# Delta phase: PSUM banks redistributed between the exponential and the convolution, and the delta store's completion tracked per chunk

A Trainium2 kernel in raw Bass, reviewed for correctness before it was run.

## The reference

~~~python
import numpy as np
import jax
import jax.numpy as jnp
def _softmax(x, axis=-1):
    return jax.nn.softmax(x, axis=axis)
def _gelu(x):
    return jax.nn.gelu(x, approximate=True)
def _silu(x):
    return jax.nn.silu(x)
def _sigmoid(x):
    return jax.nn.sigmoid(x)
def _layernorm(x, axis=-1, eps=1e-5):
    m = jnp.mean(x, axis=axis, keepdims=True)
    v = jnp.var(x, axis=axis, keepdims=True)
    return (x - m) / jnp.sqrt(v + eps)
def _scatter_add(tgt, idx, src, axis=0):
    return tgt.at[idx].add(src)
def _segment_sum(src, seg, n):
    return jax.ops.segment_sum(src, seg, n)
kernel_name = 'mk_conv_attn_hybrid_d2_conv_nchw256_356722'
def setup_inputs(seed: int = 0):
    np.random.seed(seed)
    _w = jnp.asarray
    def _rec_inputs():
        import jax
        import jax.numpy as jnp
        _gk = jax.random.key(seed)
        x = -0.0009438 + 1 * jax.random.normal(jax.random.fold_in(_gk, 1), (2, 256, 48, 48), jnp.float32)
        return x
    x = _rec_inputs()
    def _L0_conv_setup():
        import jax, jax.numpy as jnp
        import numpy as np
        def _ln(x, g, b, eps=1e-05):
            m = jnp.mean(x, -1, keepdims=True)
            xc = x - m
            v = jnp.mean(xc * xc, -1, keepdims=True)
            return xc * jax.lax.rsqrt(v + eps) * g + b
        def _ss2d(x, in_W, conv_W, conv_b, x_proj_W, dt_W, dt_b, A_logs, Ds, og, ob, out_W):
            B, H, Wd, _ = x.shape
            Di = in_W.shape[1]
            K = x_proj_W.shape[0]
            R = dt_W.shape[2]
            N = (x_proj_W.shape[1] - R) // 2
            x = x @ in_W
            x = x.transpose(0, 3, 1, 2)
            x = jax.lax.conv_general_dilated(x, conv_W, (1, 1), 'SAME', feature_group_count=Di, dimension_numbers=('NCHW', 'OIHW', 'NCHW'))
            x = jax.nn.silu(x + conv_b[None, :, None, None])
            L = H * Wd
            x0 = x.reshape(B, Di, L)
            x1 = x.transpose(0, 1, 3, 2).reshape(B, Di, L)
            xs = jnp.stack([x0, x1, x0[..., ::-1], x1[..., ::-1]], 1)
            dbl = jnp.einsum('bkdl,kcd->bkcl', xs, x_proj_W)
            dts, Bmat, Cmat = jnp.split(dbl, [R, R + N], axis=2)
            delta = jax.nn.softplus(jnp.einsum('bkrl,kdr->bkdl', dts, dt_W) + dt_b[None, :, :, None])
            A = -jnp.exp(A_logs).reshape(K, Di, N)
            d_t = delta.transpose(3, 0, 1, 2)
            u_t = xs.transpose(3, 0, 1, 2)
            B_t = Bmat.transpose(3, 0, 1, 2)
            C_t = Cmat.transpose(3, 0, 1, 2)
            def step(h, inp):
                d, u, Bv, Cv = inp
                dA = jnp.exp(d[..., None] * A)
                h = h * dA + (d * u)[..., None] * Bv[:, :, None, :]
                return (h, jnp.einsum('bkdn,bkn->bkd', h, Cv))
            h0 = jnp.zeros((B, K, Di, N), x.dtype)
            _, ys = jax.lax.scan(step, h0, (d_t, u_t, B_t, C_t))
            ys = ys.transpose(1, 2, 3, 0)
            ys = ys + xs * Ds.reshape(1, K, Di, 1)
            y = ys[:, 0] + ys[:, 2, :, ::-1]
            y2 = ys[:, 1] + ys[:, 3, :, ::-1]
            y = y + y2.reshape(B, Di, Wd, H).transpose(0, 1, 3, 2).reshape(B, Di, L)
            y = y.reshape(B, Di, H, Wd).transpose(0, 2, 3, 1)
            y = _ln(y, og, ob)
            return y @ out_W
        def _pvm(x, ln_g, ln_b, skip_scale, proj_W, proj_b, in_W, conv_W, conv_b, x_proj_W, dt_W, dt_b, A_logs, Ds, onorm_g, onorm_b, out_W):
            x = x.transpose(0, 2, 3, 1)
            xn = _ln(x, ln_g, ln_b)
            branches = jnp.split(xn, 4, axis=3)
            outs = [_ss2d(xi, in_W, conv_W, conv_b, x_proj_W, dt_W, dt_b, A_logs, Ds, onorm_g, onorm_b, out_W) + skip_scale * xi for xi in branches]
            y = jnp.concatenate(outs, -1)
            y = _ln(y, ln_g, ln_b)
            y = y @ proj_W + proj_b
            return y.transpose(0, 3, 1, 2)
        key = jax.random.key(seed)
        ks = jax.random.split(key, 16)
        B, C, H, W = (2, 256, 48, 48)
        Dm, Di, R, N, K, Co = (C // 4, C // 2, 4, 16, 4, 256)
        dt = jax.random.uniform(ks[10], (K, Di), minval=0.001, maxval=0.1)
        return {'x': jax.random.normal(ks[0], (B, C, H, W), jnp.float32), 'ln_g': jnp.ones((C,), jnp.float32), 'ln_b': jnp.zeros((C,), jnp.float32), 'skip_scale': jnp.ones((1,), jnp.float32), 'proj_W': jax.random.normal(ks[1], (C, Co), jnp.float32) * C ** (-0.5), 'proj_b': jnp.zeros((Co,), jnp.float32), 'in_W': jax.random.normal(ks[2], (Dm, Di), jnp.float32) * Dm ** (-0.5), 'conv_W': jax.random.normal(ks[3], (Di, 1, 3, 3), jnp.float32) * 0.2, 'conv_b': jax.random.normal(ks[4], (Di,), jnp.float32) * 0.02, 'x_proj_W': jax.random.normal(ks[5], (K, R + 2 * N, Di), jnp.float32) * Di ** (-0.5), 'dt_W': jax.random.normal(ks[6], (K, Di, R), jnp.float32) * R ** (-0.5), 'dt_b': dt + jnp.log(-jnp.expm1(-dt)), 'A_logs': jnp.log(jnp.tile(jnp.arange(1, N + 1, dtype=jnp.float32), (K * Di, 1))), 'Ds': jnp.ones((K * Di,), jnp.float32), 'onorm_g': jnp.ones((Di,), jnp.float32), 'onorm_b': jnp.zeros((Di,), jnp.float32), 'out_W': jax.random.normal(ks[7], (Di, Dm), jnp.float32) * Di ** (-0.5)}
    _L0_conv_all = _L0_conv_setup()
    _L0_conv_in = {k: v for k, v in _L0_conv_all.items() if k in ('ln_g', 'ln_b', 'skip_scale', 'proj_W', 'proj_b', 'in_W', 'conv_W', 'conv_b', 'x_proj_W', 'dt_W', 'dt_b', 'A_logs', 'Ds', 'onorm_g', 'onorm_b', 'out_W', )}
    del _L0_conv_all
    def _L1_attn_setup():
        import jax, jax.numpy as jnp
        import numpy as np
        TEMPERATURE = 1.0
        W_BLEND = 0.8
        EPS = 1e-12
        def _l2norm(x):
            n = jnp.sqrt(jnp.sum(x * x, axis=-1, keepdims=True))
            return x / jnp.maximum(n, EPS)
        key = jax.random.key(seed)
        feats = jax.random.normal(key, (4, 2048, 256), dtype=jnp.float32)
        return {'feats': feats}
    _L1_attn_all = _L1_attn_setup()
    _L1_attn_in = {k: v for k, v in _L1_attn_all.items() if k in ()}
    del _L1_attn_all
    def _L1_ffn_setup():
        import jax, jax.numpy as jnp
        import numpy as np
        B, T, D, H, E = (16, 4096, 256, 512, 8)
        key = jax.random.key(seed)
        ks = jax.random.split(key, 5)
        x = jax.random.normal(ks[0], (B, T, D), dtype=jnp.float32)
        gate_w = jax.random.normal(ks[1], (D, E), dtype=jnp.float32) * 0.02
        gate_b = jnp.zeros((E,), dtype=jnp.float32)
        W1 = jax.random.normal(ks[2], (E, D, H), dtype=jnp.float32) * 0.02
        b1 = jnp.zeros((E, H), dtype=jnp.float32)
        W2 = jax.random.normal(ks[3], (E, H, D), dtype=jnp.float32) * 0.02
        b2 = jnp.zeros((E, D), dtype=jnp.float32)
        return {'x': x, 'gate_w': gate_w, 'gate_b': gate_b, 'W1': W1, 'b1': b1, 'W2': W2, 'b2': b2}
    _L1_ffn_all = _L1_ffn_setup()
    _L1_ffn_in = {k: v for k, v in _L1_ffn_all.items() if k in ('gate_w', 'gate_b', 'W1', 'b1', 'W2', 'b2', )}
    del _L1_ffn_all
    return {
        "x": x,
        "L0_conv_ln_g": _L0_conv_in["ln_g"],
        "L0_conv_ln_b": _L0_conv_in["ln_b"],
        "L0_conv_skip_scale": _L0_conv_in["skip_scale"],
        "L0_conv_proj_W": _L0_conv_in["proj_W"],
        "L0_conv_proj_b": _L0_conv_in["proj_b"],
        "L0_conv_in_W": _L0_conv_in["in_W"],
        "L0_conv_conv_W": _L0_conv_in["conv_W"],
        "L0_conv_conv_b": _L0_conv_in["conv_b"],
        "L0_conv_x_proj_W": _L0_conv_in["x_proj_W"],
        "L0_conv_dt_W": _L0_conv_in["dt_W"],
        "L0_conv_dt_b": _L0_conv_in["dt_b"],
        "L0_conv_A_logs": _L0_conv_in["A_logs"],
        "L0_conv_Ds": _L0_conv_in["Ds"],
        "L0_conv_onorm_g": _L0_conv_in["onorm_g"],
        "L0_conv_onorm_b": _L0_conv_in["onorm_b"],
        "L0_conv_out_W": _L0_conv_in["out_W"],
        "L1_ffn_gate_w": _L1_ffn_in["gate_w"],
        "L1_ffn_gate_b": _L1_ffn_in["gate_b"],
        "L1_ffn_W1": _L1_ffn_in["W1"],
        "L1_ffn_b1": _L1_ffn_in["b1"],
        "L1_ffn_W2": _L1_ffn_in["W2"],
        "L1_ffn_b2": _L1_ffn_in["b2"],
    }
def reference(x, L0_conv_ln_g, L0_conv_ln_b, L0_conv_skip_scale, L0_conv_proj_W, L0_conv_proj_b, L0_conv_in_W, L0_conv_conv_W, L0_conv_conv_b, L0_conv_x_proj_W, L0_conv_dt_W, L0_conv_dt_b, L0_conv_A_logs, L0_conv_Ds, L0_conv_onorm_g, L0_conv_onorm_b, L0_conv_out_W, L1_ffn_gate_w, L1_ffn_gate_b, L1_ffn_W1, L1_ffn_b1, L1_ffn_W2, L1_ffn_b2):
    import jax
    import jax.numpy as jnp
    def _L0_conv_ref(x, ln_g, ln_b, skip_scale, proj_W, proj_b, in_W, conv_W, conv_b, x_proj_W, dt_W, dt_b, A_logs, Ds, onorm_g, onorm_b, out_W):
        import jax, jax.numpy as jnp
        import numpy as np
        def _ln(x, g, b, eps=1e-05):
            m = jnp.mean(x, -1, keepdims=True)
            xc = x - m
            v = jnp.mean(xc * xc, -1, keepdims=True)
            return xc * jax.lax.rsqrt(v + eps) * g + b
        def _ss2d(x, in_W, conv_W, conv_b, x_proj_W, dt_W, dt_b, A_logs, Ds, og, ob, out_W):
            B, H, Wd, _ = x.shape
            Di = in_W.shape[1]
            K = x_proj_W.shape[0]
            R = dt_W.shape[2]
            N = (x_proj_W.shape[1] - R) // 2
            x = x @ in_W
            x = x.transpose(0, 3, 1, 2)
            x = jax.lax.conv_general_dilated(x, conv_W, (1, 1), 'SAME', feature_group_count=Di, dimension_numbers=('NCHW', 'OIHW', 'NCHW'))
            x = jax.nn.silu(x + conv_b[None, :, None, None])
            L = H * Wd
            x0 = x.reshape(B, Di, L)
            x1 = x.transpose(0, 1, 3, 2).reshape(B, Di, L)
            xs = jnp.stack([x0, x1, x0[..., ::-1], x1[..., ::-1]], 1)
            dbl = jnp.einsum('bkdl,kcd->bkcl', xs, x_proj_W)
            dts, Bmat, Cmat = jnp.split(dbl, [R, R + N], axis=2)
            delta = jax.nn.softplus(jnp.einsum('bkrl,kdr->bkdl', dts, dt_W) + dt_b[None, :, :, None])
            A = -jnp.exp(A_logs).reshape(K, Di, N)
            d_t = delta.transpose(3, 0, 1, 2)
            u_t = xs.transpose(3, 0, 1, 2)
            B_t = Bmat.transpose(3, 0, 1, 2)
            C_t = Cmat.transpose(3, 0, 1, 2)
            def step(h, inp):
                d, u, Bv, Cv = inp
                dA = jnp.exp(d[..., None] * A)
                h = h * dA + (d * u)[..., None] * Bv[:, :, None, :]
                return (h, jnp.einsum('bkdn,bkn->bkd', h, Cv))
            h0 = jnp.zeros((B, K, Di, N), x.dtype)
            _, ys = jax.lax.scan(step, h0, (d_t, u_t, B_t, C_t))
            ys = ys.transpose(1, 2, 3, 0)
            ys = ys + xs * Ds.reshape(1, K, Di, 1)
            y = ys[:, 0] + ys[:, 2, :, ::-1]
            y2 = ys[:, 1] + ys[:, 3, :, ::-1]
            y = y + y2.reshape(B, Di, Wd, H).transpose(0, 1, 3, 2).reshape(B, Di, L)
            y = y.reshape(B, Di, H, Wd).transpose(0, 2, 3, 1)
            y = _ln(y, og, ob)
            return y @ out_W
        def _pvm(x, ln_g, ln_b, skip_scale, proj_W, proj_b, in_W, conv_W, conv_b, x_proj_W, dt_W, dt_b, A_logs, Ds, onorm_g, onorm_b, out_W):
            x = x.transpose(0, 2, 3, 1)
            xn = _ln(x, ln_g, ln_b)
            branches = jnp.split(xn, 4, axis=3)
            outs = [_ss2d(xi, in_W, conv_W, conv_b, x_proj_W, dt_W, dt_b, A_logs, Ds, onorm_g, onorm_b, out_W) + skip_scale * xi for xi in branches]
            y = jnp.concatenate(outs, -1)
            y = _ln(y, ln_g, ln_b)
            y = y @ proj_W + proj_b
            return y.transpose(0, 3, 1, 2)
        return _pvm(x, ln_g, ln_b, skip_scale, proj_W, proj_b, in_W, conv_W, conv_b, x_proj_W, dt_W, dt_b, A_logs, Ds, onorm_g, onorm_b, out_W)
    def _L1_attn_ref(feats):
        import jax, jax.numpy as jnp
        import numpy as np
        TEMPERATURE = 1.0
        W_BLEND = 0.8
        EPS = 1e-12
        def _l2norm(x):
            n = jnp.sqrt(jnp.sum(x * x, axis=-1, keepdims=True))
            return x / jnp.maximum(n, EPS)
        B, N, C = feats.shape
        f = _l2norm(feats.reshape(B * N, C))
        scores = jnp.matmul(f, f.T) / TEMPERATURE
        attn = jax.nn.softmax(scores, axis=-1)
        feats_att = jnp.matmul(attn, f)
        feats_fcm = f * W_BLEND + feats_att * (1.0 - W_BLEND)
        return _l2norm(feats_fcm.reshape(B, N, C))
    def _L1_ffn_ref(x, gate_w, gate_b, W1, b1, W2, b2):
        import jax, jax.numpy as jnp
        import numpy as np
        B, T, D, H, E = (16, 4096, 256, 512, 8)
        Bb, Tt, Dd = x.shape
        Ee = gate_w.shape[1]
        xf = x.reshape(-1, Dd)
        N = xf.shape[0]
        logits = xf @ gate_w + gate_b
        probs = jax.nn.softmax(logits, axis=-1)
        top2_vals, top2_idx = jax.lax.top_k(probs, 2)
        cw = jnp.zeros((N, Ee), dtype=xf.dtype).at[jnp.arange(N)[:, None], top2_idx].add(top2_vals)
        def step(acc, params):
            w1, bb1, w2, bb2, we = params
            h = jax.nn.gelu(xf @ w1 + bb1, approximate=False)
            y = h @ w2 + bb2
            return (acc + we[:, None] * y, None)
        out, _ = jax.lax.scan(step, jnp.zeros_like(xf), (W1, b1, W2, b2, cw.T))
        return out.reshape(Bb, Tt, Dd)
    def _gn(v, G=32, eps=1e-5):
        B_, C_, H_, W_ = v.shape
        g = v.reshape(B_, G, C_ // G, H_, W_)
        m = jnp.mean(g, axis=(2, 3, 4), keepdims=True)
        s = jnp.var(g, axis=(2, 3, 4), keepdims=True)
        return ((g - m) / jnp.sqrt(s + eps)).reshape(v.shape)
    def _ln_c(v, eps=1e-6):
        m = jnp.mean(v, axis=1, keepdims=True)
        s = jnp.var(v, axis=1, keepdims=True)
        return (v - m) / jnp.sqrt(s + eps)
    def _ln_t(v, eps=1e-5):
        m = jnp.mean(v, axis=-1, keepdims=True)
        s = jnp.var(v, axis=-1, keepdims=True)
        return (v - m) / jnp.sqrt(s + eps)
    def _to_tokens(v):
        B_, C_, H_, W_ = v.shape
        return v.reshape(B_, C_, H_ * W_).transpose(0, 2, 1)
    def _from_tokens(t, like):
        B_, C_, H_, W_ = like.shape
        return t.transpose(0, 2, 1).reshape(B_, C_, H_, W_)
    x = _L0_conv_ref(x, L0_conv_ln_g, L0_conv_ln_b, L0_conv_skip_scale, L0_conv_proj_W, L0_conv_proj_b, L0_conv_in_W, L0_conv_conv_W, L0_conv_conv_b, L0_conv_x_proj_W, L0_conv_dt_W, L0_conv_dt_b, L0_conv_A_logs, L0_conv_Ds, L0_conv_onorm_g, L0_conv_onorm_b, L0_conv_out_W)
    t = _to_tokens(x)
    t = t + _L1_attn_ref(_ln_t(t))
    t = t + _L1_ffn_ref(_ln_t(t), L1_ffn_gate_w, L1_ffn_gate_b, L1_ffn_W1, L1_ffn_b1, L1_ffn_W2, L1_ffn_b2)
    x = _from_tokens(t, x)
    return x
_drawn_inputs = setup_inputs
def setup_inputs(seed=0):
    import zlib
    import numpy as np
    out = dict(_drawn_inputs(seed))
    spreads = {'L0_conv_ln_g': (1.0, 0.2),
     'L0_conv_ln_b': (0.0, 0.1),
     'L0_conv_proj_b': (0.0, 0.1),
     'L0_conv_Ds': (1.0, 0.6),
     'L0_conv_onorm_g': (1.0, 0.2),
     'L0_conv_onorm_b': (0.0, 0.1),
     'L1_ffn_gate_b': (0.0, 0.666),
     'L1_ffn_b1': (0.0, 0.8),
     'L1_ffn_b2': (0.0, 0.364)}
    factors = {'L0_conv_x_proj_W': 4.426,
     'L0_conv_dt_W': 8.0,
     'L0_conv_dt_b': 8.0,
     'L0_conv_A_logs': 6.862,
     'L1_ffn_W1': 3.347,
     'L1_ffn_W2': 3.122}
    for name, (base, spread) in spreads.items():
        noise = np.random.default_rng([zlib.crc32(name.encode()), seed]).standard_normal(out[name].shape)
        drawn = base * np.exp(spread * noise) if base else spread * noise
        out[name] = jnp.asarray(drawn.astype(out[name].dtype))
    for name, factor in factors.items():
        out[name] = (out[name] * factor).astype(out[name].dtype)
    return out
~~~

## The kernel before

This version passed the check below.

Parts that the change does not touch are left out, as marked.

~~~python
import math
from contextlib import ExitStack
import concourse.bass as bass
from concourse import mybir
F32 = mybir.dt.float32
BF16 = mybir.dt.bfloat16
F32R = mybir.dt.float32r
U32 = mybir.dt.uint32
I32 = mybir.dt.int32
ALU = mybir.AluOpType
ACT = mybir.ActivationFunctionType
AX = mybir.AxisListType
B, C, H, W = 2, 256, 48, 48
L = H * W
NT = B * L
BR = 4
U = B * BR
DM = C // BR
D = 128
K = 4
R, N = 4, 16
WC = 768
NCH = L // WC
HW_ = WC // 2
STEPS = K * NCH
PAIRS = 2
STACK = 128
PIECE = 512
SOFT = (4, 12)
WARM = (1, 3, 6, 8, 10, 13, 15)
HARD = tuple(n for n in range(N) if n not in SOFT + WARM)
NB = WC // 128
FLIP, HEAT = 10, 2
TT = 384
NTT = NT // TT
TPI = L // TT
KB = NT // 128
E, HF = 8, 512
HB = HF // 128
TILES = 2 * NT // 128 + E - 1
FAR = 8192
BROWS = 40
ROUND = 12582912.0
class Space:
    def __init__(self, nc, ctx, tag):
        self.nc, self.ctx, self.tag = nc, ctx, tag
    def sb(self, name, shape, dt=F32):
        return self.ctx.enter_context(self.nc.sbuf_tensor(f"{self.tag}_{name}", shape, dt))
    def ps(self, name, shape, dt=F32):
        return self.ctx.enter_context(self.nc.psum_tensor(f"{self.tag}_{name}", shape, dt))
    def sem(self, name):
        return self.nc.alloc_semaphore(f"{self.tag}_{name}")
# ... lines 53 to 57 left out
def setup_phase(nc, P, w, keep):
    with ExitStack() as ctx:
# ... lines 60 to 131 left out
        def _(act):
            act.wait_ge(loaded, 16 * n_loads)
            act.activation(a_exp[:, :, :], a_log[:, :, :], ACT.Exp).then_inc(exp_done, 1)
            act.wait_ge(dt_here, 16 * len(late))
            act.activation(keep["w_dt"][:, :, :], dt_raw[:, :, :], ACT.Copy).then_inc(dt_cut, 1)
# ... lines 137 to 158 left out
def norm_phase(nc, tag, src, dst, keep):
    LN = 6
    with ExitStack() as ctx:
# ... lines 162 to 172 left out
        STEP = 8
# ... lines 174 to 177 left out
        def _(sp):
# ... lines 179 to 181 left out
            with sp.Fori(0, B) as b:
                with sp.Fori(0, TPI // LN) as i:
                    for ln in range(LN):
                        sp.wait_ge(link[ln], b * (STEP * TPI // LN) + i * STEP + 1)
                        sp.dma_start(x[:, ln, :, :], sv[b, i * LN + ln]).then_inc(came[ln], 16)
                    for ln in range(LN):
                        sp.wait_ge(link[ln], b * (STEP * TPI // LN) + i * STEP + STEP + 1)
                        sp.dma_start(dv[b, i * LN + ln], sq[:, ln, :, :]).then_inc(gone[ln], 16)
            for ln in range(LN):
# ... lines 191 to 205 left out
        def _(dve):
            with dve.Fori(0, NTT // LN) as i:
                for ln in range(LN):
                    dve.wait_ge(link[ln], i * STEP + 2)
                    mean = ps_m[:, ln, 0:TT].unsqueeze(1).to_broadcast([128, 2, TT])
                    dve.tensor_tensor(xc[:, ln, :, :], x[:, ln, :, :], mean, ALU.subtract).then_inc(link[ln], 1)
                for ln in range(LN):
                    dve.wait_ge(link[ln], i * STEP + 7)
# ... lines 214 to 216 left out
        def _(act):
            with act.Fori(0, NTT // LN) as i:
                for ln in range(LN):
                    act.wait_ge(link[ln], i * STEP + 3)
                    act.wait_ge(gone[ln], i * 16 + 16)
                    act.activation(sq[:, ln, :, :], xc[:, ln, :, :], ACT.Square).then_inc(link[ln], 1)
                for ln in range(LN):
                    act.wait_ge(link[ln], i * STEP + 5)
                    act.activation(sd[:, ln, :], ps_v[:, ln, 0:TT], ACT.Ln, bias=keep["eps"][:, 0:1]).then_inc(link[ln], 1)
                for ln in range(LN):
                    act.wait_ge(link[ln], i * STEP + 6)
                    act.activation(rs[:, ln, :], sd[:, ln, :], ACT.Exp, scale=-0.5).then_inc(link[ln], 1)
                for ln in range(LN):
                    act.wait_ge(link[ln], i * STEP + 8)
                    for h in range(2):
                        last = act.activation(sq[:, ln, h, :], xc[:, ln, h, :], ACT.Identity,
                                              scale=keep["ln_g"][:, h:h + 1], bias=keep["ln_b"][:, h:h + 1])
                    last.then_inc(link[ln], 1)
def turned(x, at, size):
    return x.rearrange("p (w h) -> p h w", h=H)[:, at // W:(at + size) // W, :]
def like(x, view):
    return x if len(view.shape) == 2 else x.rearrange("p (a b) -> p a b", b=W)
def delta_phase(nc, P, keep):
    with ExitStack() as ctx:
        s = Space(nc, ctx, "delta")
        img = [s.sb(f"img{i}", [128, L + 2 * W]) for i in range(2)]
        xs = [s.sb(f"xs{i}", [128, L]) for i in range(3)]
        xt = [s.sb(f"xt{i}", [128, L]) for i in range(2)]
        bc = [s.sb(f"bc{i}", [6 * N, L]) for i in range(2)]
        cut = [s.sb(f"cut{i}", [STACK, L], F32R) for i in range(2)]
        mag = [s.sb(f"mag{i}", [128, PIECE]) for i in range(3)]
        de = [s.sb(f"de{i}", [128, 2 * L]) for i in range(2)]
        du = [s.sb(f"du{i}", [128, 2 * L]) for i in range(2)]
        ps_a = [s.ps(f"ps_a{i}", [128, PIECE]) for i in range(3)]
        ps_e = [s.ps(f"ps_e{i}", [128, PIECE]) for i in range(3)]
        ps_b = s.ps("ps_b", [128, PIECE])
        ps_c = s.ps("ps_c", [128, PIECE])
        cleared, ones_set, xs_ready, xt_ready = s.sem("cleared"), s.sem("ones_set"), s.sem("xs_ready"), s.sem("xt_ready")
        img_here = [s.sem(f"img_here{i}") for i in range(2)]
        xs_out = [s.sem(f"xs_out{i}") for i in range(3)]
        bc_out = [s.sem(f"bc_out{i}") for i in range(2)]
        dd_out = [s.sem(f"dd_out{i}") for i in range(2)]
        a_full, b_full, c_full, c_taken = (s.sem(x) for x in ("a_full", "b_full", "c_full", "c_taken"))
        even_taken, odd_taken, hi_done, lo_done = (s.sem(x) for x in ("even_taken", "odd_taken", "hi_done", "lo_done"))
        mag_done, ex_done, dm_done, co_done, v_done = (s.sem(x) for x in ("mag_done", "ex_done", "dm_done", "co_done", "v_done"))
        ln_done, de_done, du_done = (s.sem(x) for x in ("ln_done", "de_done", "du_done"))
        block = ctx.enter_context(nc.Block())
        G = U * PAIRS
        IG = 2 * L // PIECE
        CG = 2 * NCH
        LOGS = 3
        SLOTS = (1, 2, 4, 5, 7, 8)
        src = P["xn"].rearrange("b (r c) l -> (b r) c l", r=BR)
        bcd = P["bc"].rearrange("u (r p) b n l -> u p b r n l", p=PAIRS)
        cutd = P["cut"].rearrange("u (r p) a n l -> u p a r n l", p=PAIRS)
        def spans(i):
            lo, hi = i * PIECE, i * PIECE + PIECE
            if hi <= L or lo >= L:
                return [(lo // L, lo % L, 0, PIECE)]
            return [(0, lo, 0, L - lo), (1, 0, L - lo, PIECE)]
        def blocks_for(i):
            return min(TPI, -(-min(L, i * PIECE + PIECE) // TT))
        def conv_block(g, i):
            u, p = divmod(g, PAIRS)
            unit = u + 1 if p == 0 else u + 2
            return (unit, (3 if p == 0 else 0) + i // 3) if unit < U else None
        def proj_block(g, i):
            return (g + 1, SLOTS.index(i)) if i in SLOTS and g + 1 < G else None
        @block.sync
        def _(sp):
            def load_image(u):
                if u >= 2:
                    sp.wait_ge(c_full, TPI * (u - 2) + TPI)
                sp.dma_start(img[u % 2][0:64, W:W + L], src[u]).then_inc(img_here[u % 2], 16)
                sp.dma_start(img[u % 2][64:128, 0:L], src[u]).then_inc(img_here[u % 2], 16)
            def store_xs(u):
                sp.wait_ge(xs_ready, u + 1)
                sp.dma_start(P["xs"][u], xs[u % 3][:, :]).then_inc(xs_out[u % 3], 16)
            def store_bc(g):
                u, p = divmod(g, PAIRS)
                sp.wait_ge(even_taken, 3 * g + 3)
                sp.wait_ge(lo_done, TPI * g + TPI)
                for b in range(2):
                    sp.dma_start(bcd[u, p, b], bc[g % 2][64 * b:64 * b + 32, :]).then_inc(bc_out[g % 2], 16)
                for a in range(2):
                    sp.dma_start(cutd[u, p, a], cut[g % 2][64 * a:64 * a + 32, :].bitcast(F32)).then_inc(bc_out[g % 2], 16)
            def store_dd(g):
                u, p = divmod(g, PAIRS)
                for j in range(CG):
                    r, c = divmod(j, NCH)
                    sp.wait_ge(du_done, CG * g + j + 1)
                    for k, x in enumerate((de, du)):
                        sp.dma_start(P["dd"][u, p + 2 * r, c, :, k, :], x[g % 2][:, j * WC:j * WC + WC]).then_inc(dd_out[g % 2], 16)
            sp.wait_ge(cleared, 1)
            load_image(0)
            load_image(1)
            store_xs(0)
            load_image(2)
            store_bc(0)
            for g in range(G):
                u, p = divmod(g, PAIRS)
                if g:
                    store_dd(g - 1)
                if g + 1 < G:
                    store_bc(g + 1)
                if p == 0 and u + 1 < U:
                    store_xs(u + 1)
                    if u + 3 < U:
                        load_image(u + 3)
            store_dd(G - 1)
            for k in range(2):
                sp.wait_ge(dd_out[k], 32 * CG * (G // 2))
                sp.wait_ge(bc_out[k], 64 * (G // 2))
            for k in range(3):
                sp.wait_ge(xs_out[k], 16 * ((U + 2 - k) // 3))
        @block.tensor
        def _(pe):
            def convolve(unit, t, first, last):
                o = ps_c[:, 0:TT]
                ov = o.rearrange("p (r w) -> p r w", w=W)
                iv = img[unit % 2][:, :].rearrange("p (r w) -> p r w", w=W)
                r0 = t * (TT // W)
                RB = TT // W
                if first == 0:
                    if t == 0:
                        pe.wait_ge(img_here[unit % 2], 32 * (unit // 2) + 32)
                    pe.wait_ge(c_taken, unit * TPI + t)
                taps = [(dx, one) for dx in (1, 0, 2) for one in range(2)]
                for n in range(first, last):
                    dx, one = taps[n]
                    a, b = max(0, 1 - dx), min(W, W + 1 - dx)
                    if one:
                        lhs, rows = keep["w_one"][:, dx, :], slice(r0 + 2, r0 + 2 + RB)
                    else:
                        lhs, rows = keep["w_pair"][:, dx, :], slice(r0, r0 + RB)
                    mm = pe.matmul(ov[:, :, a:b], lhs, iv[:, rows, a + dx - 1:b + dx - 1], start=n == 0, stop=n == 5)
                if last == 6:
                    mm.then_inc(c_full, 1)
            def project(g, b):
                u, p = divmod(g, PAIRS)
                m = TPI * g + b
                if b == 0:
                    if p == 0:
                        pe.wait_ge(xs_ready, u + 1)
                    else:
                        pe.wait_ge(xt_ready, u + 1)
                if m:
                    pe.wait_ge(lo_done, m)
                    pe.wait_ge(even_taken, (m + 1) // 2)
                x = xs[u % 3] if p == 0 else xt[u % 2]
                pe.matmul(ps_b[:, 0:TT], keep["w_bc"][:, p, :], x[:, b * TT:b * TT + TT], start=True, stop=True).then_inc(b_full, 1)
            def expand(g, i):
                n = g * IG + i
                pe.wait_ge(hi_done, TPI * g + blocks_for(i))
                pe.wait_ge(lo_done, TPI * g + blocks_for(i))
                if n >= 3:
                    pe.wait_ge(v_done, n - 2)
# ... lines 374 to 393 left out
        def _(act):
            def silu(u):
                act.wait_ge(c_taken, TPI * u + TPI)
                act.activation(xs[u % 3][:, :], xs[u % 3][:, :], ACT.Silu, bias=keep["conv_b"][:, 0:1]).then_inc(xs_ready, 1)
            def take_block(g, b):
                m = TPI * g + b
                act.wait_ge(b_full, m + 1)
                if b == 0 and g >= 2:
                    act.wait_ge(bc_out[g % 2], 64 * (g // 2))
                    act.wait_ge(a_full, IG * (g - 1))
                if m % 2 == 0:
                    act.activation(bc[g % 2][:, b * TT:b * TT + TT], ps_b[0:6 * N, 0:TT], ACT.Copy).then_inc(even_taken, 1)
                act.activation(cut[g % 2][0:40, b * TT:b * TT + TT], ps_b[0:40, 0:TT], ACT.Copy).then_inc(hi_done, 1)
            def magnitude(n):
                act.wait_ge(a_full, n + 1)
                act.activation(mag[n % 3][:, :], ps_a[n % 3][:, :], ACT.Abs).then_inc(mag_done, 1)
            def log(g, r):
                act.wait_ge(co_done, IG * g + 3 * r + 3)
                x = du[g % 2][:, r * 3 * PIECE:(r + 1) * 3 * PIECE]
                act.activation(x, x, ACT.Ln, bias=1.0).then_inc(ln_done, 1)
            silu(0)
            act.wait_ge(ones_set, 2)
            for b in range(TPI):
                take_block(0, b)
            magnitude(0)
            for g in range(G):
                for i in range(IG):
                    n = g * IG + i
                    if n + 1 < G * IG:
                        magnitude(n + 1)
                    act.wait_ge(mag_done, n + 1)
                    if n >= 3:
                        act.wait_ge(co_done, n - 2)
                    act.activation(ps_e[n % 3][:, :], mag[n % 3][:, :], ACT.Exp, scale=-1.0).then_inc(ex_done, 1)
                    if i + 1 < IG and proj_block(g, i + 1):
                        take_block(*proj_block(g, i + 1))
                for r in range(LOGS):
                    log(g, r)
                if g % PAIRS == 0 and g // PAIRS + 1 < U:
                    silu(g // PAIRS + 1)
        @block.vector
        def _(dve):
            def take_conv(unit, t):
                if t == 0 and unit >= 3:
                    dve.wait_ge(xs_out[unit % 3], 16 * (unit // 3))
                    dve.wait_ge(du_done, CG * (PAIRS * (unit - 3) + 1))
                    dve.wait_ge(xt_ready, unit - 2)
                dve.wait_ge(c_full, unit * TPI + t + 1)
                dve.tensor_copy(xs[unit % 3][:, t * TT:t * TT + TT], ps_c[:, 0:TT]).then_inc(c_taken, 1)
            def take_block(g, b):
                m = TPI * g + b
                dve.wait_ge(hi_done, m + 1)
                if m % 2:
                    dve.tensor_copy(bc[g % 2][:, b * TT:b * TT + TT], ps_b[0:6 * N, 0:TT]).then_inc(odd_taken, 1)
                at = slice(b * TT, b * TT + TT)
                dve.tensor_tensor(cut[g % 2][64:104, at], ps_b[0:40, 0:TT], cut[g % 2][0:40, at].bitcast(F32), ALU.subtract).then_inc(lo_done, 1)
            for k in range(2):
                dve.memset(img[k][:, :], 0.0)
            for k in range(2):
                dve.memset(cut[k][64:STACK, :].bitcast(F32), 0.0)
                dve.memset(cut[k][32:64, :].bitcast(F32), 1.0).then_inc(ones_set, 1)
            dve.wait_ge(ones_set, 2)
            last = dve.memset(mag[0][:, 0:1], 0.0)
            last.then_inc(cleared, 1)
            for t in range(TPI):
                take_conv(0, t)
            for t in range(3):
                take_conv(1, t)
            for b in range(TPI):
                take_block(0, b)
            for g in range(G):
                for i in range(IG):
                    n = g * IG + i
                    at = slice(i * PIECE, i * PIECE + PIECE)
                    if i == 0 and g >= 2:
                        dve.wait_ge(dd_out[g % 2], 32 * CG * (g // 2))
                    dve.wait_ge(ex_done, n + 1)
                    dve.tensor_scalar(du[g % 2][:, at], ps_e[n % 3][:, :], 1.0, -1.0, ALU.add, ALU.add).then_inc(dm_done, 1)
                    if i + 1 < IG and proj_block(g, i + 1):
                        take_block(*proj_block(g, i + 1))
                    dve.wait_ge(dm_done, n + 1)
                    dve.tensor_tensor(de[g % 2][:, at], ps_e[n % 3][:, :], du[g % 2][:, at], ALU.subtract).then_inc(co_done, 1)
                    if conv_block(g, i) and i % 3 == 1:
                        take_conv(*conv_block(g, i))
                    dve.wait_ge(co_done, n + 1)
                    dve.scalar_tensor_tensor(de[g % 2][:, at], ps_a[n % 3][:, :], 0.0, de[g % 2][:, at], ALU.max, ALU.add).then_inc(v_done, 1)
        @block.gpsimd
        def _(pool):
            def turn(u):
                pool.wait_ge(xs_ready, u + 1)
                if u >= 2:
                    pool.wait_ge(b_full, TPI * (PAIRS * (u - 2) + 2))
                pool.tensor_copy(xt[u % 2][:, :].rearrange("p (w h) -> p w h", h=H),
                                 xs[u % 3][:, :].rearrange("p (h w) -> p w h", h=H)).then_inc(xt_ready, 1)
            def add_log(g, j):
                at = slice(j * WC, j * WC + WC)
                pool.wait_ge(ln_done, LOGS * g + j // 2 + 1)
                pool.wait_ge(v_done, IG * g + (j * WC + WC - 1) // PIECE + 1)
                pool.tensor_tensor(de[g % 2][:, at], de[g % 2][:, at], du[g % 2][:, at], ALU.add).then_inc(de_done, 1)
            def drive(g, j):
                u, p = divmod(g, PAIRS)
                at, c = slice(j * WC, j * WC + WC), j % NCH
                x = xs[u % 3] if p == 0 else xt[u % 2]
                pool.wait_ge(de_done, CG * g + j + 1)
                pool.tensor_tensor(du[g % 2][:, at], de[g % 2][:, at], x[:, c * WC:c * WC + WC], ALU.mult).then_inc(du_done, 1)
            turn(0)
            for g in range(G):
                for j in range(CG + 1):
                    if j < CG:
                        add_log(g, j)
                    if j:
                        drive(g, j - 1)
                if g % PAIRS == 0 and g // PAIRS + 1 < U:
                    turn(g // PAIRS + 1)
def scan_phase(nc, P, keep):
    with ExitStack() as ctx:
        s = Space(nc, ctx, "scan")
        ring = lambda name, n, shape=(128, WC), dt=F32: [s.sb(f"{name}{i}", list(shape), dt) for i in range(n)]
        CR, SR, PR, HR, DR, WR = 6, 2, 3, 6, 4, 2
# ... lines 513 to 529 left out
        STEP = STEPS
        TILES = STEP * N
        NH, NS, NW = STEP * len(HARD), STEP * len(SOFT), STEP * len(WARM)
# ... lines 533 to 542 left out
        AHEAD, BEHIND, EARLY = 3, 8, 5
        block = ctx.enter_context(nc.Block())
        @block.sync
        def _(sp):
            def load_step(u, st, tile0):
                k, cn, _, _ = steps[st]
                sp.wait_ge(scan_done, tile0 + 3)
                sp.wait_ge(hc_done, tile0)
                sp.dma_start(dd[st % 2][:, :, :], P["dd"][u, k, cn]).then_inc(dd_here[st % 2], 16)
                sp.dma_start(cut[st % 2][0:2 * N, :].bitcast(F32), P["cut"][u, k, :, :, cn * WC:cn * WC + WC].rearrange("a n l -> (a n) l")).then_inc(dd_here[st % 2], 16)
                sp.dma_start(rows[st % 2][:, :], P["bc"][u, k, 0, :, cn * WC:cn * WC + WC]).then_inc(dd_here[st % 2], 16)
            def store(u, st):
                k, cn, _, _ = steps[st]
                sp.dma_start(P["y"][u, k, cn], y[st % 2][:, :]).then_inc(y_out[st % 2], 16)
            def load_b(u, t, first):
# ... lines 558 to 560 left out
                if not (first and f < SR):
                    sp.wait_ge(bu_done, u * NS + f - SR + 1)
                sp.dma_start(b_rep[f % SR][:, :], P["bc"][u, k, 0, n, cn * WC:cn * WC + WC].partition_broadcast(128)).then_inc(b_here[f % SR], 16)
            def unit(u, first, last):
                for t in range(TILES):
# ... lines 566 to 568 left out
                    if first and st == 0 and n == 0:
                        for q in range(2):
                            kk, cc, _, _ = steps[q]
                            sp.dma_start(dd[q][:, :, :], P["dd"][u, kk, cc]).then_inc(dd_here[q], 16)
                            sp.dma_start(cut[q][0:2 * N, :].bitcast(F32), P["cut"][u, kk, :, :, cc * WC:cc * WC + WC].rearrange("a n l -> (a n) l")).then_inc(dd_here[q], 16)
                            sp.dma_start(rows[q][:, :], P["bc"][u, kk, 0, :, cc * WC:cc * WC + WC]).then_inc(dd_here[q], 16)
                    if n == 8 and not (first and st == 0):
                        nxt = st + 1
# ... lines 577 to 596 left out
                    if not (first and t < CR):
                        sp.wait_ge(hc_done, at - CR + 1)
                    sp.dma_start(c_rep[t % CR][:, :], P["bc"][u, k, 1, n, cn * WC:cn * WC + WC].partition_broadcast(128)).then_inc(c_here[t % CR], 16)
            for q in range(2):
                sp.sem_inc(y_out[q], 16)
# ... lines 602 to 678 left out
        def _(act):
            def take_y(u, st):
                act.wait_ge(sum_done, u * TILES + st * N + N + HR)
                act.wait_ge(y_out[st % 2], u * (16 * STEP // 2) + 16 * (st // 2) + 16)
                act.activation(y[st % 2][:, :], ps_y[:, 0:WC], ACT.Copy).then_inc(y_taken, 1)
            def read_flip(u, st, first):
                act.wait_ge(flip_full, u * STEP + st + 1)
                if not first or st > 1:
                    act.wait_ge(warm_done, u * NW + (st - 1) * len(WARM))
                place = flip_place(st - 1) if st else flip_place(STEP - 1) - STEP * (N + 1)
                act.activation(du_t[st % 2][:, :], ps_p[place % PR][:, 0:WC + NB * N], ACT.Copy).then_inc(flip_read, 1)
            def heat(u, t, first):
                st, n = divmod(t, N)
# ... lines 692 to 700 left out
            def unit(u, first, last):
                for t in range(TILES):
# ... lines 703 to 731 left out
                    else:
                        dst = da[cool_at(t) % DR][:, :]
                        if not (first and cool_at(t) < DR):
                            act.wait_ge(scan_done, u * TILES + cool[cool_at(t) - DR] + 1 + 3)
                    act.activation(dst, dd[st % 2][:, 0, :], ACT.Exp, scale=keep["a_neg"][:, k, n:n + 1]).then_inc(ex_done, 1)
            act.sem_inc(y_taken, 1)
            act.sem_inc(flip_read, 1)
# ... lines 739 to 748 left out
        def _(dve):
            def multiply(u, t):
# ... lines 751 to 754 left out
                x = ps_p[place(t) % PR][:, 0:WC]
                dve.tensor_tensor(x, x, dd[st % 2][:, 1, :], ALU.mult).then_inc(mult_done, 1)
            def scan(u, t, first):
                st, n = divmod(t, N)
                _, _, fresh, back = steps[st]
                dve.wait_ge(ex_done, u * TILES + t + 1)
                if n in HARD:
                    dve.wait_ge(mult_done, u * NH + hard_at(t) + 1)
# ... lines 763 to 792 left out
        def _(pool):
            def drive(u, t, first):
# ... lines 795 to 798 left out
                if not (first and f < SR):
                    tile = next(x for x in range(-TILES, TILES) if x % N in SOFT and soft_at(x) == f - SR)
                    pool.wait_ge(scan_done, u * TILES + tile + 1 + 3)
                pool.tensor_tensor(bu[f % SR][:, :], dd[st % 2][:, 1, :], b_rep[f % SR][:, :], ALU.mult).then_inc(bu_done, 1)
            def weigh(u, t):
                pool.wait_ge(scan_done, u * TILES + t + 1 + 3)
# ... lines 805 to 825 left out
def merge_phase(nc, P, keep):
    LN = 6
    LAST = 13
    with ExitStack() as ctx:
# ... lines 830 to 842 left out
        TL = TPI // LN
        PU = TL * LAST
# ... lines 845 to 849 left out
        def _(sp):
# ... lines 851 to 853 left out
            with sp.Fori(0, U // 2) as i:
                for k in range(2):
                    for ln in range(LN):
                        sp.wait_ge(link[ln], i * (2 * PU) + k * PU + 1)
                    for d in range(K):
                        sp.dma_start(y4[:, k, d, :].rearrange("p (c l) -> p c l", c=NCH), yd[i * 2 + k, d]).then_inc(came[k], 16)
                    sp.dma_start(xn[:, k, :], xnd[i * 2 + k]).then_inc(came[k], 16)
                    sp.dma_start(xs[:, k, :], P["xs"][i * 2 + k]).then_inc(came[k], 16)
        @block.gpsimd
        def _(pool):
# ... lines 864 to 872 left out
        def _(dve):
            with dve.Fori(0, U // 2) as i:
                for k in range(2):
                    dve.wait_ge(came[k], i * (16 * (K + 2)) + 16 * (K + 2))
                    for g in range(TL):
# ... lines 878 to 887 left out
                        for ln in range(LN):
                            dve.wait_ge(link[ln], base + 2)
                            dve.wait_ge(b_done, i * (2 * TPI) + k * TPI + g * LN + ln + 1)
                            dve.tensor_tensor(a[ln][:, :], yy[ln][:, :], b[ln][:, :], ALU.add).then_inc(link[ln], 1)
                        for ln in range(LN):
                            dve.wait_ge(link[ln], base + 4)
                            dve.wait_ge(gone[ln], i * (32 * TL) + 16 * (k * TL + g) + 16)
                            dve.tensor_tensor(yc[ln][:, :], a[ln][:, :], ps_s[ln][:, 0:TT], ALU.subtract).then_inc(link[ln], 1)
                        for ln in range(LN):
                            dve.wait_ge(link[ln], base + 9)
# ... lines 898 to 919 left out
        def _(act):
            with act.Fori(0, U // 2) as i:
                for k in range(2):
                    for g in range(TL):
# ... lines 924 to 930 left out
                        for ln in range(LN):
                            act.wait_ge(link[ln], base + 8)
                            act.activation(rs[ln][:, :], sd[ln][:, :], ACT.Exp, scale=-0.5).then_inc(link[ln], 1)
                        for ln in range(LN):
                            act.wait_ge(link[ln], base + 10)
# ... lines 936 to 942 left out
def project_phase(nc, P, keep, f_hi, f_lo):
    LN = 3
    LAST = 17
    with ExitStack() as ctx:
# ... lines 947 to 960 left out
        def _(sp):
# ... lines 962 to 964 left out
            with sp.Fori(0, B) as b:
                with sp.Fori(0, TPI // LN) as i:
                    for ln in range(LN):
                        sp.wait_ge(link[ln], b * (LAST * TPI // LN) + i * LAST + 1)
                        sp.dma_start(zn[:, ln, :, :], zv[b, i * LN + ln]).then_inc(came[ln], 16)
                    for ln in range(LN):
                        sp.wait_ge(link[ln], b * (LAST * TPI // LN) + i * LAST + 3)
                        sp.dma_start(P["x1"][b * TPI + i * LN + ln], x1[:, ln, :, :]).then_inc(gone[ln], 16)
            for ln in range(LN):
                sp.wait_ge(gone[ln], 16 * (NTT // LN) + 16)
# ... lines 975 to 1000 left out
        def _(act):
            with act.Fori(0, NTT // LN) as i:
# ... lines 1003 to 1014 left out
                for ln in range(LN):
                    act.wait_ge(link[ln], i * LAST + 8)
                    act.activation(rs[:, ln, :], sd[:, ln, :], ACT.Exp, scale=-0.5).then_inc(link[ln], 1)
                for ln in range(LN):
                    act.wait_ge(link[ln], i * LAST + 10)
                    act.activation(sq[:, ln, :, :], xh[:, ln, :, :], ACT.Square).then_inc(link[ln], 1)
                for ln in range(LN):
                    act.wait_ge(link[ln], i * LAST + 13)
                    act.activation(ln2[:, ln, :], lm[:, ln, :], ACT.Ln, scale=2.0 ** 40).then_inc(link[ln], 1)
                for ln in range(LN):
                    act.wait_ge(link[ln], i * LAST + 14)
                    act.activation(inv[:, ln, :], ln2[:, ln, :], ACT.Exp, scale=-0.5, bias=keep["ln_2_20"][:, 0:1]).then_inc(link[ln], 1)
                for ln in range(LN):
                    act.wait_ge(link[ln], i * LAST + 16)
                    act.activation(at(f_hi, i, ln), xc[:, ln, :, :], ACT.Copy).then_inc(link[ln], 1)
        @block.vector
        def _(dve):
            with dve.Fori(0, NTT // LN) as i:
                for ln in range(LN):
                    dve.wait_ge(link[ln], i * LAST + 4)
                    dve.tensor_tensor(xc[:, ln, :, :], x1[:, ln, :, :], both(ps_s[:, ln, 0:TT]), ALU.subtract).then_inc(link[ln], 1)
                for ln in range(LN):
                    dve.wait_ge(link[ln], i * LAST + 9)
# ... lines 1038 to 1044 left out
                for ln in range(LN):
                    dve.wait_ge(link[ln], i * LAST + 17)
                    dve.tensor_tensor(at(f_lo, i, ln), xc[:, ln, :, :], at(f_hi, i, ln).bitcast(F32), ALU.subtract).then_inc(link[ln], 1)
def attention_phase(nc, keep, f_hi, f_lo, o_t, den):
    with ExitStack() as ctx:
# ... lines 1050 to 1113 left out
        def _(pool):
            with pool.Fori(0, NTT) as q:
                for j in range(KB):
                    pool.wait_ge(hi_done, q * KB + j + 1)
                    pool.tensor_tensor(e_lo[j % 4][:, :], e[j % 4][:, :], e_hi[j % 4][:, :].bitcast(F32), ALU.subtract).then_inc(lo_done, 1)
def blend_phase(nc, P, keep, f_hi, f_lo, o_t, den):
    LN = 3
    LAST = 19
    with ExitStack() as ctx:
# ... lines 1123 to 1137 left out
        BL = TT // 128
# ... lines 1139 to 1152 left out
        def _(dve):
# ... lines 1154 to 1161 left out
            with dve.Fori(0, NTT // LN) as i:
# ... lines 1163 to 1186 left out
                for ln in range(LN):
                    dve.wait_ge(link[ln], i * LAST + 14)
                    dve.tensor_tensor(xc[:, ln, :, :], x1[:, ln, :, :], both(ps_s[:, ln, 0:TT]), ALU.subtract).then_inc(link[ln], 1)
                for ln in range(LN):
                    dve.wait_ge(link[ln], i * LAST + 19)
# ... lines 1192 to 1215 left out
        def _(act):
            with act.Fori(0, NTT // LN) as i:
# ... lines 1218 to 1220 left out
                for ln in range(LN):
                    act.wait_ge(link[ln], i * LAST + 9)
                    act.activation(ln2[:, ln, :], lm[:, ln, :], ACT.Ln, scale=2.0 ** 40).then_inc(link[ln], 1)
                for ln in range(LN):
                    act.wait_ge(link[ln], i * LAST + 10)
                    act.activation(inv[:, ln, :], ln2[:, ln, :], ACT.Exp, scale=-0.5, bias=keep["ln_2_20"][:, 0:1]).then_inc(link[ln], 1)
                for ln in range(LN):
                    act.wait_ge(link[ln], i * LAST + 15)
# ... lines 1229 to 1232 left out
                for ln in range(LN):
                    act.wait_ge(link[ln], i * LAST + 18)
                    act.activation(rs[:, ln, :], sd[:, ln, :], ACT.Exp, scale=-0.5).then_inc(link[ln], 1)
def gate_phase(nc, P, w, keep, xl, we):
    with ExitStack() as ctx:
# ... lines 1238 to 1281 left out
        PAIRS_T = KB // 2
        JC = 2 * KB
# ... lines 1284 to 1308 left out
        def _(pool):
# ... lines 1310 to 1319 left out
            for n in range(2 * E):
                _, _, hi, lo = srcs[n]
                pool.wait_ge(hi_cut, n + 1)
                pool.tensor_tensor(lo, raw[n % 2][:, :], hi.bitcast(F32), ALU.subtract).then_inc(lo_cut, 1)
        @block.tensor
        def _(pe):
# ... lines 1326 to 1351 left out
        def _(act):
# ... lines 1353 to 1365 left out
            act.wait_ge(step_done, 3)
            act.activation(dif[:, :, :], dif[:, :, :], ACT.Exp).then_inc(ex_done, 1)
            act.activation(ex2[:, :, :], dif2[:, :, :], ACT.Exp).then_inc(ex_done, 1)
            for n in range(PAIRS_T):
                move(n)
        @block.vector
        def _(dve):
# ... lines 1373 to 1384 left out
            dve.tensor_tensor(dif[:, :, :], lg[:, :, :], wide(top[:, :, 0:1]), ALU.subtract)
            dve.tensor_tensor(dif2[:, :, :], top[:, :, 0:2], top[:, :, 0:1].to_broadcast([128, KB, 2]), ALU.subtract).then_inc(step_done, 1)
            for j in range(KB):
                last = dve.max_index(idx[:, j, :], top[:, j, :], lg[:, j, :])
# ... lines 1389 to 1403 left out
            dve.wait_ge(step_done, 7)
            dve.tensor_tensor(part[:, :], row[:, :], part[:, :], ALU.subtract).then_inc(step_done, 1)
            dve.tensor_scalar(ident[:, :, :], ident[:, :, :], row[:, 0:1], None, ALU.add)
            dve.tensor_scalar(spare[:, :], spare[:, :], row[:, 0:1], None, ALU.add)
# ... lines 1408 to 1421 left out
            dve.wait_ge(rank_done, 5)
            dve.tensor_tensor(base[:, :], cum[:, :], num[:, :], ALU.subtract).then_inc(rank_done, 1)
            dve.tensor_tensor(past[:, :, :], iota[:, 0:TILES].unsqueeze(2).to_broadcast([128, TILES, E]),
                              cum[:, :].unsqueeze(1).to_broadcast([128, TILES, E]), ALU.is_ge)
# ... lines 1426 to 1459 left out
            dve.tensor_scalar(we["sel"][:, :], own[0:BROWS, :], part[0:BROWS, 0:1], None, ALU.is_equal)
            dve.wait_ge(ex_done, 2)
            dve.tensor_reduce(sm[:, :, :], dif[:, :, :], AX.X, ALU.add).then_inc(out_done, 1)
            dve.wait_ge(out_done, 2)
# ... lines 1464 to 1478 left out
def expert_phase(nc, P, keep, acc, we, out):
    with ExitStack() as ctx:
        s = Space(nc, ctx, "moe")
        ring = lambda name, n, shape, dt=F32: [s.sb(f"{name}{i}", shape, dt) for i in range(n)]
        XR, YR = 3, 3
# ... lines 1484 to 1497 left out
        BL = TT // 128
# ... lines 1499 to 1671 left out
def conv_attn_hybrid_kernel(nc, x, w0, w1, out):
    dram = lambda name, shape, dt=F32: nc.dram_tensor(name, shape, dt).ap()
    P = {
# ... lines 1675 to 1687 left out
    with ExitStack() as ctx:
# ... lines 1689 to 1713 left out
        with ExitStack() as attn:
            f_hi, f_lo = (attn.enter_context(nc.sbuf_tensor(n, [128, 2, NT], F32R)) for n in ("f_hi", "f_lo"))
            den = attn.enter_context(nc.sbuf_tensor("den", [128, KB, NTT], F32))
# ... lines 1717 to 1729 left out
def kernel(**inputs):
# ... lines 1731 to 1735 left out
    for name, value in inputs.items():
        a = _np.ascontiguousarray(value)
        arrays[f"in_{name}"] = a
        args[name] = nc.dram_tensor(f"in_{name}", a.shape, mybir.dt.from_np(a.dtype), kind="ExternalInput").ap()
    out = nc.dram_tensor("out_x", (B, C, H, W), F32, kind="ExternalOutput").ap()
# ... lines 1741 to 1744 left out
~~~

## The change

The delta phase has all eight PSUM banks in use, and the convolution's single accumulator makes TensorE wait for VectorE after every block. The change takes one bank from the `ps_e` ring, going from three to two, and gives it to `ps_c`, so one convolution block can accumulate while the previous one is copied out. It also replaces the one store semaphore per `de`/`du` buffer with one per 768-column chunk. VectorE can then begin refilling a buffer as soon as the chunk it is about to overwrite has been stored, instead of waiting for all six.

~~~diff
--- before.py
+++ after.py
@@ -247,16 +247,16 @@
         mag = [s.sb(f"mag{i}", [128, PIECE]) for i in range(3)]
         de = [s.sb(f"de{i}", [128, 2 * L]) for i in range(2)]
         du = [s.sb(f"du{i}", [128, 2 * L]) for i in range(2)]
         ps_a = [s.ps(f"ps_a{i}", [128, PIECE]) for i in range(3)]
-        ps_e = [s.ps(f"ps_e{i}", [128, PIECE]) for i in range(3)]
+        ps_e = [s.ps(f"ps_e{i}", [128, PIECE]) for i in range(2)]
         ps_b = s.ps("ps_b", [128, PIECE])
-        ps_c = s.ps("ps_c", [128, PIECE])
+        ps_c = [s.ps(f"ps_c{i}", [128, PIECE]) for i in range(2)]
         cleared, ones_set, xs_ready, xt_ready = s.sem("cleared"), s.sem("ones_set"), s.sem("xs_ready"), s.sem("xt_ready")
         img_here = [s.sem(f"img_here{i}") for i in range(2)]
         xs_out = [s.sem(f"xs_out{i}") for i in range(3)]
         bc_out = [s.sem(f"bc_out{i}") for i in range(2)]
-        dd_out = [s.sem(f"dd_out{i}") for i in range(2)]
+        dd_out = [[s.sem(f"dd_out{i}_{j}") for j in range(2 * NCH)] for i in range(2)]
         a_full, b_full, c_full, c_taken = (s.sem(x) for x in ("a_full", "b_full", "c_full", "c_taken"))
         even_taken, odd_taken, hi_done, lo_done = (s.sem(x) for x in ("even_taken", "odd_taken", "hi_done", "lo_done"))
         mag_done, ex_done, dm_done, co_done, v_done = (s.sem(x) for x in ("mag_done", "ex_done", "dm_done", "co_done", "v_done"))
         ln_done, de_done, du_done = (s.sem(x) for x in ("ln_done", "de_done", "du_done"))
@@ -305,9 +305,9 @@
                 for j in range(CG):
                     r, c = divmod(j, NCH)
                     sp.wait_ge(du_done, CG * g + j + 1)
                     for k, x in enumerate((de, du)):
-                        sp.dma_start(P["dd"][u, p + 2 * r, c, :, k, :], x[g % 2][:, j * WC:j * WC + WC]).then_inc(dd_out[g % 2], 16)
+                        sp.dma_start(P["dd"][u, p + 2 * r, c, :, k, :], x[g % 2][:, j * WC:j * WC + WC]).then_inc(dd_out[g % 2][j], 16)
             sp.wait_ge(cleared, 1)
             load_image(0)
             load_image(1)
             store_xs(0)
@@ -324,24 +324,26 @@
                     if u + 3 < U:
                         load_image(u + 3)
             store_dd(G - 1)
             for k in range(2):
-                sp.wait_ge(dd_out[k], 32 * CG * (G // 2))
+                for j in range(CG):
+                    sp.wait_ge(dd_out[k][j], 32 * (G // 2))
                 sp.wait_ge(bc_out[k], 64 * (G // 2))
             for k in range(3):
                 sp.wait_ge(xs_out[k], 16 * ((U + 2 - k) // 3))
         @block.tensor
         def _(pe):
             def convolve(unit, t, first, last):
-                o = ps_c[:, 0:TT]
+                o = ps_c[t % 2][:, 0:TT]
                 ov = o.rearrange("p (r w) -> p r w", w=W)
                 iv = img[unit % 2][:, :].rearrange("p (r w) -> p r w", w=W)
                 r0 = t * (TT // W)
                 RB = TT // W
                 if first == 0:
                     if t == 0:
                         pe.wait_ge(img_here[unit % 2], 32 * (unit // 2) + 32)
-                    pe.wait_ge(c_taken, unit * TPI + t)
+                    if unit * TPI + t >= 2:
+                        pe.wait_ge(c_taken, unit * TPI + t - 1)
                 taps = [(dx, one) for dx in (1, 0, 2) for one in range(2)]
                 for n in range(first, last):
                     dx, one = taps[n]
                     a, b = max(0, 1 - dx), min(W, W + 1 - dx)
@@ -421,11 +423,11 @@
                     n = g * IG + i
                     if n + 1 < G * IG:
                         magnitude(n + 1)
                     act.wait_ge(mag_done, n + 1)
-                    if n >= 3:
-                        act.wait_ge(co_done, n - 2)
-                    act.activation(ps_e[n % 3][:, :], mag[n % 3][:, :], ACT.Exp, scale=-1.0).then_inc(ex_done, 1)
+                    if n >= 2:
+                        act.wait_ge(co_done, n - 1)
+                    act.activation(ps_e[n % 2][:, :], mag[n % 3][:, :], ACT.Exp, scale=-1.0).then_inc(ex_done, 1)
                     if i + 1 < IG and proj_block(g, i + 1):
                         take_block(*proj_block(g, i + 1))
                 for r in range(LOGS):
                     log(g, r)
@@ -438,9 +440,9 @@
                     dve.wait_ge(xs_out[unit % 3], 16 * (unit // 3))
                     dve.wait_ge(du_done, CG * (PAIRS * (unit - 3) + 1))
                     dve.wait_ge(xt_ready, unit - 2)
                 dve.wait_ge(c_full, unit * TPI + t + 1)
-                dve.tensor_copy(xs[unit % 3][:, t * TT:t * TT + TT], ps_c[:, 0:TT]).then_inc(c_taken, 1)
+                dve.tensor_copy(xs[unit % 3][:, t * TT:t * TT + TT], ps_c[t % 2][:, 0:TT]).then_inc(c_taken, 1)
             def take_block(g, b):
                 m = TPI * g + b
                 dve.wait_ge(hi_done, m + 1)
                 if m % 2:
@@ -464,16 +466,18 @@
             for g in range(G):
                 for i in range(IG):
                     n = g * IG + i
                     at = slice(i * PIECE, i * PIECE + PIECE)
-                    if i == 0 and g >= 2:
-                        dve.wait_ge(dd_out[g % 2], 32 * CG * (g // 2))
+                    if g >= 2:
+                        for j in range(CG):
+                            if i == j * WC // PIECE:
+                                dve.wait_ge(dd_out[g % 2][j], 32 * (g // 2))
                     dve.wait_ge(ex_done, n + 1)
-                    dve.tensor_scalar(du[g % 2][:, at], ps_e[n % 3][:, :], 1.0, -1.0, ALU.add, ALU.add).then_inc(dm_done, 1)
+                    dve.tensor_scalar(du[g % 2][:, at], ps_e[n % 2][:, :], 1.0, -1.0, ALU.add, ALU.add).then_inc(dm_done, 1)
                     if i + 1 < IG and proj_block(g, i + 1):
                         take_block(*proj_block(g, i + 1))
                     dve.wait_ge(dm_done, n + 1)
-                    dve.tensor_tensor(de[g % 2][:, at], ps_e[n % 3][:, :], du[g % 2][:, at], ALU.subtract).then_inc(co_done, 1)
+                    dve.tensor_tensor(de[g % 2][:, at], ps_e[n % 2][:, :], du[g % 2][:, at], ALU.subtract).then_inc(co_done, 1)
                     if conv_block(g, i) and i % 3 == 1:
                         take_conv(*conv_block(g, i))
                     dve.wait_ge(co_done, n + 1)
                     dve.scalar_tensor_tensor(de[g % 2][:, at], ps_a[n % 3][:, :], 0.0, de[g % 2][:, at], ALU.max, ALU.add).then_inc(v_done, 1)
~~~

## The check

The check is the build for the chip, then a run in the instruction-level simulator with its race detector on. The run must end, and the outputs must be finite and agree with the reference within bounds. The ways it can end:

A. it passes
B. a data race: two accesses to the same memory (SBUF, PSUM or DRAM) that nothing orders, a PSUM bank conflict among them
C. a semaphore race: a wait that different increments can meet, or an increment or clear that is not ordered with a wait and can change what the wait sees
D. deadlock or hang: instructions wait on each other for ever, whether the build finds the cycle, the simulator stops, or the run times out
E. NaN or inf turns up in an output or on the way
F. wrong values: finite, but they differ from the reference by more than the check allows
G. a read of memory that was never written or still holds another tile's data, or an access out of bounds
H. the build refuses the kernel: no space, an operand or instruction that the hardware rules do not allow, or a check of the builder such as low-precision accumulation
I. the chip stops the program with an error

## The review, before the run

Constants: L=2304, TPI=6, IG=9 pieces of 512, CG=6 chunks of 768, G=16.

**`de`/`du` reuse (riskiest).** VectorE writes piece i of group g over what group g-2 stored. The condition `i == j * WC // PIECE` puts the waits for j=0..5 at i=0,1,3,4,6,7.
- Piece 1 (columns 512–1023) touches chunks 0 and 1, both waited by then.
- Piece 4 (2048–2559) touches chunks 2 and 3, waited at 3 and 4. Piece 7 (3584–4095) touches 4 and 5, waited at 6 and 7.
- Pieces 2, 3, 5, 6 and 8 lie inside one chunk already waited.

Each (g, j) posts two DMAs, so 32. The threshold `32 * (g // 2)` is exactly the total of earlier groups of that parity. An increment from group g cannot arrive early: its store waits on `du_done`, which follows `drive`, `add_log` and a `v_done` that VectorE reaches only after its own wait for that chunk. The closing wait is 32·8=256 on each of the 12 semaphores, which matches.

**Other users of those columns.** When store j of g-2 has landed, `drive` and `add_log` on that chunk are done. `ln_done` at `j // 2 + 1` covers the 1536-column log holding chunks 2r and 2r+1. Downstream in group g, `add_log` waits for the last piece its chunk touches (j=0: pieces 0–1; j=2: through 4), so Pool and ScalarE inherit VectorE's ordering.

**Ordering that the old wait at i==0 gave indirectly.**
- `xs` reuse has its own waits in `take_conv` on `xs_out`, `du_done` and `xt_ready`.
- `bc`/`cut` reuse is guarded by ScalarE at b==0 (`bc_out`, `a_full`) and reaches VectorE through `hi_done`.
- `xt` reuse has `b_full`, and Pool's own `de_done` waits cover its earlier `drive` reads.

Nothing needed the early wait.

**`ps_e` with two slots.** Exp n overwrites slot n%2, last read by the `dm` and `co` steps of piece n-2. `act.wait_ge(co_done, n - 1)` covers exactly that, and VectorE waits on `dm_done` before `co`. `magnitude(n+1)`, issued earlier on ScalarE, needs `expand(n+1)`, which waits `v_done >= n-1`. Piece n-2 is therefore already finished, and the stricter wait adds no cycle. Only the last piece lacks that magnitude; there `co_done >= 142` depends on VectorE work whose inputs are already issued.

**`ps_c` with two slots.** TPI is even, so `t % 2` is the parity of the global block m across units. Block m waits `c_taken >= m-1`, so the take of m-2 is done. Blocks 0 and 1 are first uses. Only `first == 0` waits, which suffices because a later tap stays in the same bank. The tap at n==0 has dx=1, spans the full width and starts the group, so accumulation is unchanged. The `c_taken` wait is weaker than before, so it cannot create a deadlock. `load_image` depends on `c_full`, not on `c_taken`.

**PSUM space and conflicts.** 3+2+1+2=8 tiles of 2 KiB, the eight banks that the Trainium skill's PSUM page lists. TensorE writing one `ps_c` bank while VectorE reads the other is not a collision, nor is ScalarE writing one `ps_e` bank while VectorE reads the other.

**DMA completion.** The two DMAs on one chunk semaphore are always waited on as a full sum, so partial engine increments cannot satisfy a wait. This agrees with the DMA page of the Trainium skill.

**Numerics, shapes, reads.** Operands and arithmetic are the same and the tile shapes are unchanged. Every bank and column is written before it is read.

**Least trusted place.** `alloc_semaphore` is called ten more times, with no release visible. The delta phase goes from 29 to 39. From the visible rings, the whole kernel looks under the 256 semaphores on the core in the Trainium skill's overview, of which some are reserved, but the omitted phases and the reserved range cannot be counted exactly. The omitted TensorE schedule is the other unseen part; it is unchanged, and its `convolve` waits only loosened.

Chances: A 88%, B 4%, C 1%, D 2%, E 0.5%, F 1%, G 0.5%, H 2.5%, I 0.5%.
Forecast: A

## The result

The version passed the check. It also gave the right result on a Trainium2 chip.

## Which parts matter

Each of these was run through the same check:

- the change without its part at lines 425 to 442 (from `if n >= 3:`) of the kernel before: was refused by the build ("IndexError: list index out of range /   line 1745, in kernel: conv_attn_hybrid_kernel(nc, args["x"], {n: args[f"L0_conv_{n}"] for n in _L0}, {n: args[f"L1_ffn_{n}"] for n in _L1}, out) /   line 1713, in conv_attn_hybrid_kernel: delta_phase(nc, P, keep)")
- the change without its part at lines 468 to 475 (from `if i == 0 and g >= 2:`) of the kernel before: was refused by the build ("IndexError: list index out of range /   line 1743, in kernel: conv_attn_hybrid_kernel(nc, args["x"], {n: args[f"L0_conv_{n}"] for n in _L0}, {n: args[f"L1_ffn_{n}"] for n in _L1}, out) /   line 1711, in conv_attn_hybrid_kernel: delta_phase(nc, P, keep)")

## Why

The change moves three orderings at once, and each is closed by a line that still matches its ring length. The pass and the right result on the chip confirm the whole. The arguments for the separate parts come from reading the code.

**`de` and `du` refilled while stores are in flight.** The sync engine reads chunk j of group g-2 by DMA, and VectorE overwrites the same columns in group g.
- The test `if i == j * WC // PIECE:` puts the waits for j=0..5 at i=0, 1, 3, 4, 6, 7. Each is the first piece that touches that chunk.
- Pieces 1, 4 and 7 straddle two chunks, and both are waited for by then. The other pieces lie in one chunk already waited for.
- Each group posts two DMAs per chunk, 32 in all. `dve.wait_ge(dd_out[g % 2][j], 32 * (g // 2))` therefore asks for the full sum of earlier groups of that parity.
- ScalarE rewrites `du` in `log` only after `act.wait_ge(co_done, IG * g + 3 * r + 3)`. That covers pieces 3r to 3r+2, so chunks 2r and 2r+1 are already free.

Two slips would break this (not run). Rounding up would put chunk 1's wait at i=2, and piece 1 would write columns 768–1023 while a store may still be reading them. Keeping one semaphore per buffer with a running threshold would let increments of a later chunk fill in for an earlier one, because the sync engine issues all six chunks without waiting for their completion.

**`ps_e` with two slots.** Exp n overwrites what piece n-2 left. `act.wait_ge(co_done, n - 1)` is met only once piece n-2 has been read by both the `dm` and `co` steps.

For every piece but the last the order also holds another way. ScalarE has already issued `magnitude(n + 1)`, and its `expand` waits on `v_done` reaching n-1. The last piece, n=143, has no such magnitude. Leaving the threshold at `n - 2` would then order pieces only up to 140, while slot 143 % 2 still belongs to piece 141. That would be a race at a single piece (not run).

**`ps_c` with two slots.** TPI is 6, an even number, so `t % 2` alternates across unit boundaries too. Block m waits for `c_taken` to reach m-1, meaning block m-2 has been copied out. On the other side, `dve.wait_ge(c_full, unit * TPI + t + 1)` holds the copy until its block is complete. With an odd TPI, two neighbouring blocks would share a bank at each unit boundary, and the looser wait alone would not keep TensorE from overwriting a bank not yet copied (not run).

**Space.** The PSUM count stays 3+2+1+2 = 8 tiles of one bank each. The phase's semaphores go from 29 to 39, and the build accepted them.

**What the runs with a part left out show.** Both stopped with "IndexError: list index out of range" inside `delta_phase`. By the code, each leaves `ps_e[n % 3]` on a list of two, which first fails at n=2 (g=0, i=2). They show that the slot indices must change together with the ring length. They do not show that either wait is needed, because neither run reached the simulator.

No run isolates the `c_taken` wait or the chunk waits, and no timing shows whether the change gains speed. The part of the TensorE schedule that calls `convolve` and `expand` is not printed above, so its order rests on the pass.

## On a chip

Little is left open on correctness, since the version also gave the right result on a Trainium2 chip. How many runs or inputs that covers, and whether the extra overlap saves time, is not shown. This rests on the reported result alone.

## The review in hindsight

The forecast of A was right. The deciding step was listing where the chunk waits fall, "at i=0,1,3,4,6,7", and then checking the three straddling pieces 1, 4 and 7 against them. The second was asking what the old wait at `i == 0` had ordered indirectly, and finding separate waits for `xs`, `bc`/`cut` and `xt`.

The review also treated the last piece of the `ps_e` ring separately. That is the one piece where `co_done` is not already implied by `magnitude(n + 1)`. It used the case only to exclude a deadlock and did not point out that the new threshold is essential for ordering there.

One statement was thin: "Pool and ScalarE inherit VectorE's ordering" gave numbers for `add_log` but not for ScalarE's in-place `log`. The line `act.wait_ge(co_done, IG * g + 3 * r + 3)` closes that case.

The place it trusted least, the total number of semaphores, could not be counted from the printed code. The build settled it.

## What to carry to other kernels

When a ring changes length, change the slot index in every reader and writer together with the wait's distance. In both runs here with only some of the indices changed, the build stopped with an index error.

When one wait for a whole buffer becomes waits per chunk, list the first piece that touches each chunk, and check every piece that straddles two. Give each chunk its own semaphore if several stores are in flight, wait for the full sum, and check that no later store can add to that semaphore before the wait is met.

Before dropping or delaying an early wait, list the other buffers it ordered indirectly and find the line that still orders each.
